# A change to a kernel

A Trainium2 kernel in raw Bass for eight cores. Each change is traced through the code before it is run; then its result is given, and at the end why.

## The inputs

From the reference program:

~~~python
kernel_name = 'mk_seq_preln_d1_jaxref_2048_41bc7e'
def setup_inputs(seed: int = 0):
    np.random.seed(seed)
    _w = jnp.asarray
    def _L0_attn_setup():
        import jax, jax.numpy as jnp
        import numpy as np
        B, S, DIM = (2, 2048, 2048)
        H, HD = (16, 128)
        WIN = 512
        ROPE_BASE = 10000.0
        INIT_STD = 0.02
        def _rope(x, cos, sin):
            x1 = x[..., 0::2]
            x2 = x[..., 1::2]
            c = cos[None, None]
            s = sin[None, None]
            r1 = x1 * c - x2 * s
            r2 = x1 * s + x2 * c
            return jnp.stack([r1, r2], axis=-1).reshape(x.shape)
        key = jax.random.key(seed)
        ks = jax.random.split(key, 5)
        x = jax.random.normal(ks[0], (B, S, DIM), dtype=jnp.float32)
        Wq = jax.random.normal(ks[1], (DIM, DIM), dtype=jnp.float32) * INIT_STD
        Wk = jax.random.normal(ks[2], (DIM, DIM), dtype=jnp.float32) * INIT_STD
        Wv = jax.random.normal(ks[3], (DIM, DIM), dtype=jnp.float32) * INIT_STD
        Wo = jax.random.normal(ks[4], (DIM, DIM), dtype=jnp.float32) * INIT_STD
        return {'x': x, 'Wq': Wq, 'Wk': Wk, 'Wv': Wv, 'Wo': Wo}
    _L0_attn_in = _L0_attn_setup()
    def _L0_ffn_setup():
        import jax, jax.numpy as jnp
        import numpy as np
        key = jax.random.key(seed)
        k1, k2, k3, k4, k5 = jax.random.split(key, 5)
        B, L, H, N = (2, 2048, 2048, 8192)
        x = jax.random.normal(k1, (B, L, H), dtype=jnp.float32)
        W0 = jax.random.normal(k2, (N, H), dtype=jnp.float32) * (1.0 / np.sqrt(H))
        bias0 = jax.random.normal(k3, (N,), dtype=jnp.float32) * 0.02
        W1 = jax.random.normal(k4, (H, N), dtype=jnp.float32) * (1.0 / np.sqrt(N))
        bias1 = jax.random.normal(k5, (H,), dtype=jnp.float32) * 0.02
        return {'x': x, 'W0': W0, 'bias0': bias0, 'W1': W1, 'bias1': bias1}
    _L0_ffn_in = _L0_ffn_setup()
    _d = {
        "L0_attn_x": _L0_attn_in["x"],
        "L0_attn_Wq": _L0_attn_in["Wq"],
        "L0_attn_Wk": _L0_attn_in["Wk"],
        "L0_attn_Wv": _L0_attn_in["Wv"],
        "L0_attn_Wo": _L0_attn_in["Wo"],
        "L0_ffn_W0": _L0_ffn_in["W0"],
        "L0_ffn_bias0": _L0_ffn_in["bias0"],
        "L0_ffn_W1": _L0_ffn_in["W1"],
        "L0_ffn_bias1": _L0_ffn_in["bias1"],
    }
    _x0 = _d["L0_attn_x"]
    _d["L0_attn_x"] = jax.random.normal(jax.random.fold_in(jax.random.key(seed), 1), (2, 8192, 2048), dtype=_x0.dtype)
    del _x0
    return _d
~~~

## The kernel

This version passes the check below. Parts that the changes do not touch are left out, as marked.

~~~python
import numpy as np
import ml_dtypes
from contextlib import ExitStack
import concourse.bass as bass
import concourse.mybir as mybir
from concourse.bass_utils import run_bass_kernel_spmd
F32 = mybir.dt.float32
F16 = mybir.dt.float16
BF16 = mybir.dt.bfloat16
AF = mybir.ActivationFunctionType
OP = mybir.AluOpType
AX = mybir.AxisListType
BF = ml_dtypes.bfloat16
B, S, D, H, HD, WIN = 2, 8192, 2048, 16, 128, 512
TOWN = 2048
CTX = TOWN + WIN
NI = D // 128
NT0 = CTX // 128
DFF = 8192
SCALE = float(HD) ** -0.5
NEGM = -1.0e9
EPS = 1e-5
DMA_SCRATCH = 8192
NPROJ = 224
NWO = 64
NQ = 4 * (NPROJ + NWO)
NSTEP = 256
NGRP = 64
NPAIR = 72
def item(i):
    u, r = divmod(i, 28)
    if r < 4:
        return u, 0, "kkvv"[r], r % 2
    b, r = divmod(r - 4, 6)
    return u, b + 1, "kkqqvv"[r], r % 2
def pair_of(i):
    u, r = divmod(i, 28)
    if r < 4:
        return 9 * u
    b, r = divmod(r - 4, 6)
    return 9 * u + 1 + 2 * b + r // 2
def step(s):
    u, r = divmod(s, 32)
    return u, 1 + r // 8, (r // 4) % 2, r % 4
def table(keys):
    t = {}
    for n, q in keys:
        t.setdefault(q, []).append(n)
    return t
S_KEY = [44 + (7 * s) // 2 + max(0, 16 - s // 4) for s in range(NSTEP)]
T_KEY = [k + 4 for k in S_KEY]
G_KEY = [T_KEY[4 * g + 3] + (14 if g < 56 else 8) for g in range(NGRP)]
V_KEY = [k + 4 for k in G_KEY]
PAIR_LAST = [i for i in range(NPROJ) if item(i)[2] != "v" and item(i)[3] == 1]
R_KEY = [4 * i + 7 for i in PAIR_LAST]
TR_KEY = ([-20, -15, -10, -5] + [4 * t for t in range(8)]
          + [32, 37, 42, 47, 52, 58, 64, 70])
def wq(t):
    return 4 * NPROJ + 16 * t
T_S = table(enumerate(S_KEY))
T_T = table(enumerate(T_KEY))
T_G = table(enumerate(G_KEY))
T_V = table(enumerate(V_KEY))
T_M = table((s, k + 1) for s, k in enumerate(S_KEY))
T_X = table((s, k + 2) for s, k in enumerate(S_KEY))
T_N = table((s, k + 3) for s, k in enumerate(S_KEY))
T_O = table((g, k + 2) for g, k in enumerate(V_KEY))
T_OST = table((g, k + 3) for g, k in enumerate(V_KEY))
T_EV = table((i, 4 * i + 4) for i in range(NPROJ))
T_RM = table(enumerate(R_KEY))
T_RA = table((r, k + 1) for r, k in enumerate(R_KEY))
T_TR = table(enumerate(TR_KEY))
T_TE = table((t, k + 2) for t, k in enumerate(TR_KEY))
T_ST = table((t, k - 5) for t, k in enumerate(TR_KEY))
T_NM = table((t, k - 4) for t, k in enumerate(TR_KEY))
T_LN = table((t, k - 3) for t, k in enumerate(TR_KEY))
T_YA = table((w, 4 * (NPROJ + w) + 4) for w in range(NWO))
T_YS = table((w, 4 * (NPROJ + w) + 5) for w in range(NWO))
T_NM2 = table((t, wq(t) + (22 if t < 15 else 18)) for t in range(16))
T_LN2 = table((t, wq(t) + (23 if t < 15 else 19)) for t in range(16))
T_YST = table((t, wq(t) + (20 if t < 15 else 18)) for t in range(16))
T_LST = table((t, wq(t) + (27 if t < 15 else 20)) for t in range(16))
T_XL = table((t, max(wq(t) - 28, 0 if t == 0 else 4 * NPROJ + 1))
             for t in range(16))
T_LL = table((t, max(wq(t) + 34, 4 * NPROJ + 70 + 4 * t)) for t in range(8))
T_TSUM = table((p, 4 * (NPROJ + 51) + 6 * p) for p in range(4))
T_W0S = table([(0, 4 * (NPROJ + 58))])
Q0, Q1 = -26, NQ + 32
F2U = []
def visits(op, group, p0, p1):
    F2U.extend((op, t, p0, p1 - p0) for t in group)
GA, GB = (0, 1, 2, 3), (4, 5, 6, 7)
for _op, (_g, _h) in enumerate(((GA, GB), (GB, GA))):
    _o = 32 * _op
    for (_a, _b), _v in zip(((0, 6), (6, 12), (12, 20), (20, 26)), range(4)):
# ... lines 96 to 99 left out
NPOS = 64
F2_FIRST = [min(u for u, (o, t, p, n) in enumerate(F2U) if p <= q < p + n)
            for q in range(NPOS)]
F2_LAST = [max(u for u, (o, t, p, n) in enumerate(F2U) if p <= q < p + n)
           for q in range(NPOS)]
F2_T0 = {(o, t): min(u for u, x in enumerate(F2U) if x[:2] == (o, t))
         for o in range(2) for t in range(8)}
F2_T1 = {(o, t): max(u for u, x in enumerate(F2U) if x[:2] == (o, t))
         for o in range(2) for t in range(8)}
F2_ORD = {x: n for n, x in enumerate(sorted(F2_T1, key=lambda x: F2_T1[x]))}
OUT_AT = {}
for _x in sorted(F2_T1, key=lambda x: F2_T1[x]):
# ... lines 112 to 115 left out
for _q in range(NW1, NPOS):
    _u = max(min(_u + 1, F2_FIRST[_q] - 4), F2_LAST[_q - NW1])
    W1_LOAD.setdefault(_u, []).append(_q)
    W1S_MID.setdefault(min(_u + 2, F2_FIRST[_q] - 1), []).append(_q)
Y_ADD, Y_NEXT = {}, {}
for _op in range(2):
    for _t in range(8):
        _vis = [u for u, x in enumerate(F2U) if x[:2] == (_op, _t)]
        _v = _t % 3
        Y_ADD.setdefault(_vis[_v] + 1, []).append((_op, _t))
        Y_NEXT[_op, _t] = _vis[_v + 1]
def build_nc():
    nc = bass.Bass("TRN2", target_bir_lowering=False,
                   dynamic_dma_scratch_size=DMA_SCRATCH)
    def dram_in(name, shape, dtype=F32):
        return nc.dram_tensor(name, shape, dtype, kind="ExternalInput").ap()
    def dram_tmp(name, shape, dtype):
        return nc.dram_tensor(name, shape, dtype, kind="Internal").ap()
    x_ctx = dram_in("x_ctx", [CTX, D])
    wqkv = dram_in("wqkv", [8 * 3 * 4 * 128, 1024])
    wo_l = dram_in("wo_l", [4 * 128, 8192])
    w0_l = dram_in("w0_l", [16 * 128, 8192])
    w1_l = dram_in("w1_l", [64 * 128, 2048])
    bias0_t = dram_in("bias0_t", [128, 64])
    bias1_r = dram_in("bias1_r", [1, D])
    cc_in = dram_in("cc", [128, CTX], F16)
    ss_in = dram_in("ss", [128, CTX], F16)
    mrow_in = dram_in("mrow", [1, 128], BF16)
    one_in = dram_in("one", [1, 32], BF16)
    idh_in = dram_in("idh", [128, 128], F16)
    mgt_in = dram_in("mgt", [128, 128], F16)
    mle_in = dram_in("mle", [128, 128], F16)
    pm_in = dram_in("pm", [128, 128], mybir.dt.uint8)
    o_sp = dram_tmp("o_sp", [4 * 128, 16 * 512], F16)
    y_sp = dram_tmp("y_sp", [TOWN, D], F32)
    l2_sp = dram_tmp("l2_sp", [TOWN, D], F16)
    g_sp = dram_tmp("g_sp", [8 * 128, 32 * 640], F16)
    out = nc.dram_tensor("out", [TOWN, D], F32, kind="ExternalOutput").ap()
    FB = (nc.sbuf_base + 31) // 32 * 32
    def at(name, shape, dt, off):
        return nc.alloc_sbuf_tensor_at(name, shape, dt, offset=FB + off)
    ln1T = [at(f"ln1T{b}", [128, 8192], F16, 16384 * b) for b in range(5)]
    wb = [[at(f"wb{j}{k}", [128, 4096], F16, 81920 + 24576 * j + 8192 * n)
           for n, k in enumerate("kvq")] for j in range(2)]
    xb = [at(f"xb{j}", [128, D], F32, 106496 + 8192 * j) for j in range(3)]
    kr = [at(f"kr{b}", [128, 1024], F16, 131072 + 2048 * b) for b in range(5)]
    vr = [at(f"vr{b}", [128, 1024], F16, 141312 + 2048 * b) for b in range(5)]
    qr = [at(f"qr{b}", [128, 1024], F16, 151552 + 2048 * b) for b in range(4)]
    ccs = at("ccs", [128, CTX], F16, 159744)
    sss = at("sss", [128, CTX], F16, 164864)
    pb = [at(f"pb{j}", [128, 512], F16, o) for j, o in enumerate(
        [169984 + 1024 * j for j in range(4)] + [188416, 189440]
        + [218112, 219136])]
    pt = [at(f"pt{j}", [128, 2048], F16, o)
          for j, o in enumerate((174080, 178176, 212992))]
    ptb = [at(f"ptb{j}", [128, 512], F16, o)
           for j, o in enumerate((182272, 183296, 217088))]
    ost = [at(f"ost{j}", [128, 512], F16, 184320 + 1024 * j) for j in range(4)]
    eb = [at(f"er{j}", [128, 1024], F16, 190464 + 2048 * j) for j in range(3)]
    es = [at(f"es{j}", [128, 1024], F16, 196608 + 2048 * j) for j in range(3)]
    lnb = [at(f"lnb{j}", [128, D], F16, 202752 + 4096 * j) for j in range(2)]
    wo = [at(f"wo{c}", [128, 8192], F16, 16384 * c) for c in range(4)]
    oT = [at("oT0", [128, 8192], F16, 81920), at("oT1", [128, 8192], F16, 114688)]
    yb = [at(f"yb{j}", [128, D], F32, o) for j, o in
          enumerate((98304, 106496, 65536, 73728))]
    xop = [at("xop0", [128, 7 * 4096], F16, 131072),
           at("xop1", [128, 7 * 4096], F16, 0)]
    w0r = [at(f"w0r{j}", [128, 16 * 512], F16, 81920 + 16384 * j)
           for j in range(3)]
    w0s = [at("w0s0", [128, 3 * 1024], F16, 196608),
           at("w0s1", [128, 3 * 1024], F16, 57344)]
    ts1 = at("ts1", [128, 512], F32, 212992)
    tac = at("tac", [128, 512], F32, 215040)
    tcc = at("tcc", [128, 512], F32, 217088)
    gst = [at("gst0", [128, 4 * 640], F16, 188416),
           at("gst1", [128, 4 * 640], F16, 202752)]
    b1t = at("b1t", [128, 1024], F32, 73728)
    aq = [at(f"aq{j}", [128, 8 * 640], F16, o)
          for j, o in enumerate((120832, 77824, 88064))]
    asum = [[at(f"as{j}{i}", [128, 1024], F16, 188416 + 4096 * j + 2048 * i)
             for i in range(2)] for j in range(2)]
    w1s = [at(f"w1s{j}", [128, 7 * 512], F16, o) for j, o in enumerate(
        [131072 + 7168 * j for j in range(8)] + [98304, 105472, 196608, 203776])]
    ebuf = [at(f"eb{j}", [128, 2048], F32, 8192 * (j - 1) if j else 112640)
            for j in range(8)]
    qa = [at(f"qa{j}", [128, 512], F32, 57344 + 2048 * j) for j in range(8)]
    u3t = [at(f"u3t{j}", [128, 512], F32, 212992 + 2048 * j) for j in range(2)]
    idh = at("idh_s", [128, 128], F16, 210944)
    mgt = at("mgt_s", [128, 128], F16, 211200)
    mle = at("mle_s", [128, 128], F16, 211456)
    pm = at("pm_s", [128, 128], mybir.dt.uint8, 211712)
    mrow = at("mrow_s", [1, 128], BF16, 211840)
    one = at("one_s", [1, 32], BF16, 212096)
    bias0_s = at("bias0_s", [128, 64], F32, 212160)
    stats = at("stats", [128, 48], F32, 212416)
    sm = at("sm", [128, 28], F32, 212608)
    aggr, rstd, nmr = sm[:, 0:4], sm[:, 4:6], sm[:, 6:8]
    rstdl, nmean, eps_t = sm[:, 8:10], sm[:, 10:12], sm[:, 12:13]
    sums, nmax, rec = sm[:, 16:20], sm[:, 20:24], sm[:, 24:28]
    ctx = ExitStack()
    with ctx:
        pk = ctx.enter_context(nc.psum_tensor("pk", [128, 3072], F32))
        ptr = [ctx.enter_context(nc.psum_tensor(f"ptr{j}", [128, 1024], F16))
               for j in range(2)]
        fs = {n: ctx.enter_context(nc.semaphore(n)) for n in (
            "sCst", "sRec", "sEps", "sTab", "sMsk", "sBn", "sAg", "sRs", "sNm", "sLn", "sTr",
            "sTe0", "sTe1", "sItem", "sEv", "sRm", "sRope", "sS", "sPc",
            "sMax", "sExp", "sNorm", "sG", "sPV", "sO", "sYe",
            "sXt", "sB0", "sW0S", "sF1P", "sF1E",
            "sF1A", "sGsum", "sGst0", "sGst1", "sAS", "sW1S", "sF2P",
            "sF2E", "sFork", "sB1L", "sFin")}
        def sems(name, n):
            return [ctx.enter_context(nc.semaphore(f"{name}{j}"))
                    for j in range(n)]
        sX, sXp = sems("sX", 3), sems("sXp", 3)
        sWK, sWV, sWQ = sems("sWK", 2), sems("sWV", 2), sems("sWQ", 2)
        sPT, sOst, sOT, sWo = sems("sPT", 8), sems("sOst", 4), sems("sOT", 4), sems("sWo", 4)
        sXw, sYs, sLs, sXd = sems("sXw", 4), sems("sYs", 4), sems("sLs", 2), sems("sXd", 2)
        sW0L, sW1L, sA = sems("sW0L", 3), sems("sW1L", NW1), sems("sA", 3)
        sY, sOut = sems("sY", 8), sems("sOut", 8)
        def sc_bank(s):
            return pk[:, (s % 2) * 512:(s % 2) * 512 + 512]
        def dg_part(s):
            return pk[:, 1024 + (s % 4) * 128:1024 + (s % 4) * 128 + 128]
        def pj_bank(i):
            c = (3, 5)[i % 2] * 512
            return pk[:, c:c + 512]
        pv_bank = pk[:, 2048:2560]
        def pe_transpose(tn, t, r):
            if r == 0:
                tn.wait_ge(fs["sLn"], t + 1)
                if t == 0:
                    tn.wait_ge(fs["sCst"], 16)
            if t >= 1:
                tn.wait_ge(fs["sTe1" if r else "sTe0"], t)
            ins = None
            for j in range(8):
                ins = tn.transpose(
                    ptr[r][:, j * 128:(j + 1) * 128],
                    lnb[t % 2][:, (8 * r + j) * 128:(8 * r + j + 1) * 128],
                    idh[:])
            ins.then_inc(fs["sTr"], 1)
        def pe_proj(tn, i, q):
            u, b, kind, half = item(i)
            w = wb[u % 2]["kvq".index(kind)]
            if q == 0:
                if i >= 2:
                    tn.wait_ge(fs["sEv"], i - 1)
# ... lines 264 to 312 left out
        def pe_scores(tn, s):
# ... lines 314 to 317 left out
            if s == 0:
                tn.wait_ge(fs["sMsk"], 5 * 16)
            if s >= 2:
                tn.wait_ge(fs["sExp"], s - 1)
# ... lines 322 to 343 left out
            if h == 0:
                tn.wait_ge(fs["sEv"], 28 * u + 6 * b + 4)
            ins = None
            for qc in range(4):
                for j in range(5):
                    kt = qc + j
                    v = vr[b - 1 + kt // 4]
                    c = (kt % 4) * 256 + h * 128
                    if j < 4:
                        p = pt[g % 3][:, qc * 512 + j * 128:
                                      qc * 512 + (j + 1) * 128]
                    else:
                        p = ptb[g % 3][:, qc * 128:(qc + 1) * 128]
                    ins = tn.matmul(pv_bank[:, qc * 128:(qc + 1) * 128],
                                    v[:, c:c + 128], p,
                                    start=(j == 0), stop=(j == 4))
            ins.then_inc(fs["sPV"], 1)
        def act_rstd(sc, n):
            j = n % 2
            sc.wait_ge(fs["sNm"], n + 1)
            sc.activation(rstdl[:, j:j + 1], aggr[:, 2 * j + 1:2 * j + 2],
                          AF.Ln, bias=eps_t).then_inc(fs["sRs"], 1)
            sc.wait_ge(fs["sRs"], 3 * n + 1)
            sc.activation(rstd[:, j:j + 1], rstdl[:, j:j + 1], AF.Exp,
                          scale=-0.5).then_inc(fs["sRs"], 1)
            sc.wait_ge(fs["sRs"], 3 * n + 2)
            sc.activation(nmr[:, j:j + 1], nmean[:, j:j + 1], AF.Identity,
                          scale=rstd[:, j:j + 1]).then_inc(fs["sRs"], 1)
            sc.wait_ge(fs["sRs"], 3 * n + 3)
        def act_norm(sc, t):
            act_rstd(sc, t)
            if t >= 2:
                sc.wait_ge(fs["sTr"], 2 * t - 2)
            sc.activation(lnb[t % 2][:], xb[t % 3][:], AF.Identity,
                          scale=rstd[:, t % 2:t % 2 + 1],
                          bias=nmr[:, t % 2:t % 2 + 1]).then_inc(fs["sLn"], 1)
        def ln1_dst(t, r):
            b, j = divmod(t, 4)
            return ln1T[b][:, :].rearrange("p (k c) -> p k c", k=16)[
                :, 8 * r:8 * r + 8, j * 128:(j + 1) * 128]
        def act_tevac(sc, t):
            sc.wait_ge(fs["sTr"], 2 * t + 2)
            sc.copy(ln1_dst(t, 1), ptr[1][:, :].rearrange(
                "p (k c) -> p k c", k=8)).then_inc(fs["sTe1"], 1)
        def act_item(sc, i):
            u, b, kind, half = item(i)
            sc.wait_ge(fs["sItem"], i + 1)
            if kind == "v":
                if u >= 1:
                    sc.wait_ge(fs["sPV"], 8 * (u - 1) + min(2 * b + 2, 8))
                dst = vr[b][:, half * 512:(half + 1) * 512]
                sc.copy(dst, pj_bank(i)).then_inc(fs["sEv"], 1)
            else:
                r = pair_of(i)
                if r >= 3:
                    sc.wait_ge(fs["sRope"], r - 2)
                dst = eb[r % 3][:, half * 512:(half + 1) * 512]
                sc.activation(dst, pj_bank(i), AF.Copy,
                              scale=SCALE if kind == "q" else 1.0
                              ).then_inc(fs["sEv"], 1)
        def act_exp(sc, s):
            sc.wait_ge(fs["sMax"], s + 1)
            if s >= 4:
                sc.wait_ge(fs["sNorm"], s - 3)
            if s >= 8:
                sc.wait_ge(sPT[s % 8], 16 * (s // 8))
            j = s % 4
            sc.activation(pb[s % 8][:], sc_bank(s), AF.Exp,
                          bias=nmax[:, j:j + 1], accum_out=sums[:, j:j + 1]
                          ).then_inc(fs["sExp"], 1)
        def act_out(sc, g):
            sc.wait_ge(fs["sPV"], g + 1)
            if g >= 4:
                sc.wait_ge(sOst[g % 4], 16 * (g // 4))
            sc.copy(ost[g % 4][:], pv_bank).then_inc(fs["sO"], 1)
        def act_norm2(sc, t):
            act_rstd(sc, NT0 + t)
            if t >= 2:
                sc.wait_ge(sLs[t % 2], 16 * (t // 2))
            sc.activation(lnb[t % 2][:], yb[t % 4][:], AF.Identity,
                          scale=rstd[:, t % 2:t % 2 + 1],
                          bias=nmr[:, t % 2:t % 2 + 1]).then_inc(fs["sLn"], 1)
        def dve_stats(v, n, k, src):
            if k == 0 and n >= 2:
                v.wait_ge(fs["sLn"], n - 1)
            c = (n % 2) * 24 + k * 6
            v.bn_stats(stats[:, c:c + 6], src).then_inc(fs["sBn"], 1)
        def dve_chain(v, n):
            j = n % 2
            v.wait_ge(fs["sBn"], 4 * n + 4)
            v.bn_aggr(aggr[:, 2 * j:2 * j + 2], stats[:, 24 * j:24 * j + 24]
                      ).then_inc(fs["sAg"], 1)
            v.wait_ge(fs["sAg"], n + 1)
            v.tensor_scalar(nmean[:, j:j + 1], aggr[:, 2 * j:2 * j + 1],
                            -1.0, None, OP.mult).then_inc(fs["sNm"], 1)
        def dve_tevac(v, t):
            v.wait_ge(fs["sTr"], 2 * t + 1)
            v.tensor_copy(ln1_dst(t, 0), ptr[0][:, :].rearrange(
                "p (k c) -> p k c", k=8)).then_inc(fs["sTe0"], 1)
        def rope_cols(r):
            u, n = divmod(r, 9)
            b = (n + 1) // 2
            return u, b, n > 0 and n % 2 == 0
        def dve_rope_mul(v, r):
            u, b, isq = rope_cols(r)
            v.wait_ge(fs["sEv"], PAIR_LAST[r] + 1)
            if r == 0:
                v.wait_ge(fs["sTab"], 32)
            e = eb[r % 3][:, :].rearrange("p (h c) -> p h c", h=2)
            w = es[r % 3][:, :].rearrange("p (h c) -> p h c", h=2)
            cb = ccs[:, b * 512:(b + 1) * 512].unsqueeze(1).broadcast_to(
                [128, 2, 512])
            sb = sss[:, b * 512:(b + 1) * 512].unsqueeze(1).broadcast_to(
                [128, 2, 512])
            v.tensor_tensor(w[0:64], e[64:128], sb[64:128], OP.mult
                            ).then_inc(fs["sRm"], 1)
            v.tensor_tensor(w[64:128], e[0:64], sb[0:64], OP.mult
                            ).then_inc(fs["sRm"], 1)
            v.wait_ge(fs["sRm"], 3 * r + 2)
            v.tensor_tensor(e, e, cb, OP.mult).then_inc(fs["sRm"], 1)
        def dve_rope_add(v, r):
            u, b, isq = rope_cols(r)
            v.wait_ge(fs["sRm"], 3 * r + 3)
            if u >= 1:
                n = 8 * b if isq else min(8 * b + 8, 32)
                v.wait_ge(fs["sS"], 32 * (u - 1) + n)
            dst = qr[b - 1] if isq else kr[b]
            v.tensor_tensor(dst[:], eb[r % 3][:], es[r % 3][:], OP.add
                            ).then_inc(fs["sRope"], 1)
        def dve_merge(v, s):
            v.wait_ge(fs["sS"], s + 1)
            bank = sc_bank(s)
            v.copy_predicated(bank[:, 0:128], pm[:], dg_part(s)
                              ).then_inc(fs["sPc"], 1)
        def dve_max(v, s):
            v.wait_ge(fs["sPc"], s + 1)
            v.tensor_reduce(nmax[:, s % 4:s % 4 + 1], sc_bank(s), AX.X, OP.max,
                            negate=True).then_inc(fs["sMax"], 1)
        def dve_pnorm(v, s):
            j = s % 4
            v.wait_ge(fs["sExp"], s + 1)
            v.reciprocal(rec[:, j:j + 1], sums[:, j:j + 1]
                         ).then_inc(fs["sRec"], 1)
            v.wait_ge(fs["sRec"], s + 1)
            v.tensor_scalar(pb[s % 8][:], pb[s % 8][:], rec[:, j:j + 1], None,
                            OP.mult).then_inc(fs["sNorm"], 1)
        def dve_tri(v, g):
            for s in range(4 * g, 4 * g + 4):
                v.wait_ge(sPT[s % 8], 16 * (s // 8 + 1))
            src = pt[g % 3][:, :].rearrange("p (q c) -> p q c", q=4)[:, :, 0:128]
            dst = ptb[g % 3][:, :].rearrange("p (q c) -> p q c", q=4)
            le = mle[:, :].unsqueeze(1).broadcast_to([128, 4, 128])
            gt = mgt[:, :].unsqueeze(1).broadcast_to([128, 4, 128])
            if g >= 3:
                v.wait_ge(fs["sPV"], g - 2)
            v.tensor_tensor(dst, src, le, OP.mult).then_inc(fs["sG"], 1)
            v.wait_ge(fs["sG"], 2 * g + 1)
            v.tensor_tensor(src, src, gt, OP.mult).then_inc(fs["sG"], 1)
        def dve_yadd(v, w):
            t, c = divmod(w, 4)
            v.wait_ge(fs["sItem"], NPROJ + w + 1)
            if c == 0:
                v.wait_ge(sXw[t % 4], 16 * (t // 4 + 1))
            y = yb[t % 4][:, c * 512:(c + 1) * 512]
            v.tensor_tensor(y, y, pj_bank(NPROJ + w), OP.add
                            ).then_inc(fs["sYe"], 1)
        def dve_ystat(v, w):
            t, c = divmod(w, 4)
            v.wait_ge(fs["sYe"], w + 1)
            dve_stats(v, NT0 + t, c, yb[t % 4][:, c * 512:(c + 1) * 512])
        def sp_ptrans(sp, s):
            g, qc = divmod(s, 4)
            sp.wait_ge(fs["sNorm"], s + 1)
            if qc == 0 and g >= 3:
                sp.wait_ge(fs["sPV"], g - 2)
            sp.dma_start_transpose(
                pt[g % 3][:, qc * 512:(qc + 1) * 512].rearrange(
                    "p (j c) -> p j c", j=4), pb[s % 8][:]
            ).then_inc(sPT[s % 8], 16)
        def sp_ostore(s, g):
            u, b, h, _ = step(4 * g)
            s.wait_ge(fs["sO"], g + 1)
            c = (2 * u + h) * 512
            s.dma_start(o_sp[(b - 1) * 128:b * 128, c:c + 512], ost[g % 4][:]
                        ).then_inc(sOst[g % 4], 16)
        def pool_oload(s, b, part):
            g = (48 if part == 0 else 56) + 2 * (b - 1)
            for gg in (g, g + 1):
                s.wait_ge(sOst[gg % 4], 16 * (gg // 4 + 1))
            if part == 0:
                s.wait_ge(fs["sItem"], (196, 224, 240, 256)[b - 1])
            c0, c1 = (0, 14 * 512) if part == 0 else (14 * 512, 8192)
            s.dma_start(oT[(b - 1) % 2][:, c0:c1],
                        o_sp[(b - 1) * 128:b * 128, c0:c1]
                        ).then_inc(sOT[2 * part + (b - 1) % 2], 16)
        def sp_xload(s, t):
            if t < 4:
                s.wait_ge(fs["sItem"], 196 if t == 0 else 224)
            else:
                s.wait_ge(sYs[t % 4], 16 * (t // 4))
                s.wait_ge(fs["sLn"], NT0 + t - 3)
            s.dma_start(yb[t % 4][:],
                        x_ctx[WIN + t * 128:WIN + (t + 1) * 128, :]
                        ).then_inc(sXw[t % 4], 16)
        def sp_ystore(s, t):
            s.wait_ge(fs["sYe"], 4 * t + 4)
            s.dma_start(y_sp[t * 128:(t + 1) * 128, :], yb[t % 4][:]
                        ).then_inc(sYs[t % 4], 16)
        def sp_l2store(s, t):
            s.wait_ge(fs["sLn"], NT0 + t + 1)
            s.dma_start(l2_sp[t * 128:(t + 1) * 128, :], lnb[t % 2][:]
                        ).then_inc(sLs[t % 2], 16)
        def load_l2(s, t):
            s.wait_ge(sLs[t % 2], 16 * (t // 2 + 1))
            for r in range(2):
                s.dma_start_transpose(
                    x_dst(t, r), l2_sp[t * 128:(t + 1) * 128,
                                       r * 1024:(r + 1) * 1024]
                ).then_inc(sXd[t // 8], 16)
        def bank(u, which):
            c = ((u % 2) * 3 + "XYZ".index(which)) * 512
            return pk[:, c:c + 512]
        def xblk(tp, blk):
            return xop[tp][:, blk * 4096:(blk + 1) * 4096]
        B11, B12, B21, B22, T1, T2, T4 = range(7)
        T3 = B12
        def w0raw(u, kh, nh):
            g = u // 2
            return w0r[g % 3][:, :].rearrange(
                "p (k n) -> p k n", n=512)[
                :, kh * 8:(kh + 1) * 8,
                (u % 2) * 256 + nh * 128:(u % 2) * 256 + (nh + 1) * 128]
        def w0sum(u, i):
            return w0s[u % 2][:, i * 1024:(i + 1) * 1024].rearrange(
                "p (k n) -> p k n", n=128)
        def gblk(u, blk):
            return gst[u % 2][:, :].rearrange(
                "p (i b c) -> p i b c", b=5, c=128)[:, :, blk, :]
# ... lines 582 to 584 left out
        def ablk(u, blk):
            nk = F2U[u][3]
            return aq[u % 3][:, 0:nk * 640].rearrange(
                "p (k b c) -> p k b c", b=5, c=128)[:, :, blk, :]
        def asblk(u, i):
            nk = F2U[u][3]
            return asum[u % 2][i][:, 0:nk * 128].rearrange(
                "p (k c) -> p k c", c=128)
        def alhs(u, blk, k):
            if blk >= S2:
                return asum[u % 2][blk - S2][:, k * 128:(k + 1) * 128]
            c = k * 640 + blk * 128
            return aq[u % 3][:, c:c + 128]
        def w1blk(pos, blk, n=1):
            return w1s[pos % NW1][:, blk * 512:(blk + n) * 512]
        def eacc(t8, i, n=1):
            return ebuf[t8][:, i * 512:(i + n) * 512]
# ... lines 602 to 605 left out
        def load_a(s, u):
            op, t8, p0, nk = F2U[u]
            st = p0 - 32 * op
            s.dma_start(aq[u % 3][:, 0:nk * 640].rearrange(
                "p (m c) -> p m c", c=640),
                gv[t8, :, st:st + nk, :]).then_inc(sA[u % 3], 16)
        def add_y(g, op, t8):
            g.dma_start(
                ebuf[t8][:, 0:2048].rearrange("p (h o) -> p h o", h=2),
                yv[t8 // 4, t8 % 4, :, :, op * 1024:(op + 1) * 1024],
                accum_op=OP.add).then_inc(sY[t8], 16)
        def load_b1(s, op):
            s.dma_start(b1t[:], bias1_r[0:1, op * 1024:(op + 1) * 1024
                                        ].partition_broadcast(128)
                        ).then_inc(fs["sB1L"], 16)
        def store_o(s, op, t8):
            s.wait_ge(fs["sFin"], 2 * (F2_ORD[op, t8] + 1))
            s.dma_start(
                ov[t8 // 4, t8 % 4, :, :, op * 1024:(op + 1) * 1024],
                ebuf[t8][:, 0:2048].rearrange("p (h o) -> p h o", h=2)
            ).then_inc(sOut[t8], 16)
        def load_w1(g, pos):
            g.dma_start(w1blk(pos, 0, 4), w1_l[pos * 128:(pos + 1) * 128, :]
                        ).then_inc(sW1L[pos % NW1], 16)
        def load_w0(g, gi, kq):
            n = gi % 16
            g.dma_start(w0r[gi % 3][:, kq * 4096:(kq + 1) * 4096],
                        w0_l[n * 128:(n + 1) * 128, kq * 4096:(kq + 1) * 4096]
                        ).then_inc(sW0L[gi % 3], 16)
        def f1_prod(tn, u, which, first, lhs, rhs_blk, last):
            tp = u // 32
            ins = None
            for k in range(8):
                ins = tn.matmul(
                    bank(u, which), lhs[:, k, :],
                    xblk(tp, rhs_blk)[:, k * 512:(k + 1) * 512],
                    start=(first and k == 0), stop=(k == 7),
                    skip_group_check=not first)
            ins.then_inc(fs["sF1P"], 1)
# ... lines 645 to 671 left out
        def f2_bank(u, which):
            if which == "V":
                return ptr[u % 2][:, :].bitcast(F32)
            return bank(u, which)
        def f2_prod(tn, u, which, first, lblk, bblk, last):
            op, t8, p0, nk = F2U[u]
            ins = None
            for k in range(nk):
                ins = tn.matmul(
                    f2_bank(u, which), alhs(u, lblk, k),
                    w1blk(p0 + k, bblk),
                    start=(first and k == 0), stop=(last and k == nk - 1),
                    skip_group_check=True)
            ins.then_inc(fs["sF2P"], 1)
        def f2_unit(tn, u):
# ... lines 687 to 691 left out
            else:
                tn.wait_ge(fs["sF1A"], 5 * (NU1 - 2 + u) + 2)
                tn.wait_ge(fs["sTe0"], NT0)
                tn.wait_ge(fs["sTe1"], NT0)
            f2_prod(tn, u, "X", True, A11, B11, False)
            f2_prod(tn, u, "V", True, S1, T1, True)
# ... lines 698 to 720 left out
        def f1_gelu(sc, u, blk_, src, n):
            sc.activation(gblk(u, blk_),
                          src.rearrange("p (i c) -> p i c", c=128),
                          AF.Gelu, bias=bias0_s[:, n:n + 1]
                          ).then_inc(fs["sF1A"], 1)
        def x_dst(t, r):
            tp, tt = divmod(t, 8)
            b = (B11, B12, B21, B22)[2 * r + tt // 4]
            c = (tt % 4) * 128
            return xblk(tp, b).rearrange(
                "p (k s) -> p k s", k=8)[:, :, c:c + 128]
# ... lines 732 to 750 left out
        def f1_gsum(v, u):
            v.wait_ge(fs["sF1A"], 5 * u + 5)
            v.tensor_add(gblk(u, S1), gblk(u, A21), gblk(u, A22)
                         ).then_inc(fs["sGsum"], 1)
            v.tensor_sub(gblk(u, S3), gblk(u, A11), gblk(u, A21)
                         ).then_inc(fs["sGsum"], 1)
        def f2_asum(v, u):
            v.wait_ge(sA[u % 3], 16 * (u // 3 + 1))
            v.tensor_sub(asblk(u, 0), ablk(u, S1), ablk(u, A11)
                         ).then_inc(fs["sAS"], 1)
            v.wait_ge(fs["sAS"], 2 * u + 1)
            v.tensor_sub(asblk(u, 1), ablk(u, A12), asblk(u, 0)
                         ).then_inc(fs["sAS"], 1)
# ... lines 764 to 808 left out
                v.wait_ge(fs["sB1L"], 16 * (op + 1))
            else:
                v.tensor_add(q, q, f2_bank(u, "V")).then_inc(fs["sF2E"], 1)
                if u == Y_NEXT[op, t8]:
                    v.wait_ge(sY[t8], 16 * (op + 1))
            for pos in W1S_MID.get(u, ()):
                f2_wsum(v, pos)
            for pe, acc, bk in ((4, C11, "X"), (5, C22, "U3"), (6, C12, "Y"),
                                (7, C21, "Z")):
                c = eacc(t8, acc)
                if bk == "U3":
                    v.wait_ge(fs["sFork"], 3 * u + 3)
                    src = u3t[u % 2][:]
                else:
                    v.wait_ge(fs["sF2P"], n + pe)
                    src = f2_bank(u, bk)
                if first:
                    h = 512 * (acc % 2)
                    v.tensor_add(c, b1t[:, h:h + 512], src
                                 ).then_inc(fs["sF2E"], 1)
                else:
                    v.tensor_add(c, c, src).then_inc(fs["sF2E"], 1)
                if bk == "X" and u + 1 < NU2:
                    f2_asum(v, u + 1)
            if last:
                v.wait_ge(fs["sF2E"], 5 * u + 5)
                for acc in (C12, C22):
                    c = eacc(t8, acc)
                    v.tensor_add(c, c, q).then_inc(fs["sFin"], 1)
        with nc.Block() as blk:
            @blk.sync
            def _(s):
                s.dma_start(idh[:], idh_in).then_inc(fs["sCst"], 16)
                for t in range(3):
                    s.dma_start(xb[t][:], x_ctx[t * 128:(t + 1) * 128, :]
                                ).then_inc(sX[t], 16)
                s.dma_start(ccs[:], cc_in).then_inc(fs["sTab"], 16)
                s.dma_start(sss[:], ss_in).then_inc(fs["sTab"], 16)
                s.dma_start(pm[:], pm_in).then_inc(fs["sMsk"], 16)
                s.dma_start(mgt[:], mgt_in).then_inc(fs["sMsk"], 16)
                s.dma_start(mle[:], mle_in).then_inc(fs["sMsk"], 16)
                s.dma_start(mrow[:], mrow_in).then_inc(fs["sMsk"], 16)
                s.dma_start(one[:], one_in).then_inc(fs["sMsk"], 16)
                s.dma_start(bias0_s[:], bias0_t).then_inc(fs["sB0"], 16)
                for q in range(Q0, Q1):
                    for n in T_T.get(q, ()):
                        sp_ptrans(s, n)
                    for g in T_OST.get(q, ()):
                        sp_ostore(s, g)
                    for t in T_XL.get(q, ()):
                        sp_xload(s, t)
                    for t in T_YST.get(q, ()):
                        sp_ystore(s, t)
                    for t in T_LST.get(q, ()):
                        sp_l2store(s, t)
                    for t in T_LL.get(q, ()):
                        if t == 0:
                            s.wait_ge(fs["sRope"], NPAIR)
                            s.wait_ge(fs["sPV"], NGRP)
                        load_l2(s, t)
                s.wait_ge(fs["sYe"], NWO)
                for u in range(NU1):
                    tp, m = divmod(u, 32)
                    if 1 <= u < 9:
                        load_l2(s, 7 + u)
                    s.wait_ge(fs["sGsum"], 2 * (u + 1))
                    s.dma_start(
                        gv[4 * tp:4 * tp + 4, :, m, :].rearrange("i p c -> p i c"),
                        gst[u % 2][:, :].rearrange("p (i c) -> p i c", i=4)
                    ).then_inc(fs["sGst0" if u % 2 == 0 else "sGst1"], 16)
                    if u == 61:
                        s.wait_ge(fs["sGst0"], 16 * 28)
                        s.wait_ge(fs["sGst1"], 16 * 28)
                        s.wait_ge(fs["sF1P"], 7 * 60)
                        s.wait_ge(fs["sW0S"], 4 * 60)
                        load_a(s, 0)
                    if u == 62:
                        s.wait_ge(fs["sF1P"], 7 * 62)
                        s.wait_ge(fs["sW0S"], 4 * 62)
                        load_a(s, 1)
                        load_a(s, 2)
                        s.wait_ge(fs["sGst0"], 16 * 32)
                        load_b1(s, 0)
                s.wait_ge(fs["sGst0"], 16 * 32)
                s.wait_ge(fs["sGst1"], 16 * 32)
                for u in range(NU2 - 3):
                    s.wait_ge(fs["sF2P"], 7 * (u + 1))
                    load_a(s, u + 3)
                    if u == 10:
                        s.wait_ge(fs["sF2E"], 5 * 8)
                        load_b1(s, 1)
                for t8 in range(8):
                    s.wait_ge(sOut[t8], 32)
            @blk.gpsimd
            def _(g):
                def load_w(u, k, sm):
                    for kg in range(4):
                        n = ((u * 3 + "kvq".index(k)) * 4 + kg) * 128
                        g.dma_start(
                            wb[u % 2]["kvq".index(k)][
                                :, kg * 1024:(kg + 1) * 1024],
                            wqkv[n:n + 128, :]).then_inc(sm[u % 2], 16)
                def load_x(t):
                    g.wait_ge(fs["sLn"], t - 2)
                    g.dma_start(xb[t % 3][:], x_ctx[t * 128:(t + 1) * 128, :]
                                ).then_inc(sXp[t % 3], 16)
                load_w(0, "k", sWK)
                load_w(0, "v", sWV)
                for t in range(3, NT0):
                    load_x(t)
                    if t == 5:
                        load_w(0, "q", sWQ)
                g.wait_ge(fs["sLn"], NT0)
                for u in range(1, 8):
                    if u >= 2:
                        g.wait_ge(fs["sItem"], 28 * (u - 1))
                    load_w(u, "k", sWK)
                    load_w(u, "v", sWV)
                    load_w(u, "q", sWQ)
                pool_oload(g, 1, 0)
                for c in range(4):
                    g.wait_ge(fs["sItem"], 200 + 6 * c)
                    g.dma_start(wo[c][:], wo_l[c * 128:(c + 1) * 128, :]
                                ).then_inc(sWo[c], 16)
                    if c == 2:
                        pool_oload(g, 1, 1)
                for b in range(2, 5):
                    pool_oload(g, b, 0)
                    pool_oload(g, b, 1)
                g.wait_ge(fs["sItem"], NPROJ + 48)
                load_w0(g, 0, 0)
                load_w0(g, 0, 1)
                g.wait_ge(fs["sLn"], NT0 + 13)
                g.wait_ge(sYs[0], 64)
                load_w0(g, 1, 0)
                g.wait_ge(fs["sLn"], NT0 + 14)
                g.wait_ge(sYs[1], 64)
                load_w0(g, 1, 1)
                g.wait_ge(fs["sItem"], NPROJ + NWO)
                load_w0(g, 2, 0)
                load_w0(g, 2, 1)
                for gi in range(3, 32):
                    g.wait_ge(fs["sF1P"], 7 * 2 * (gi - 2))
                    g.wait_ge(fs["sW0S"], 4 * 2 * (gi - 2))
# ... lines 953 to 974 left out
            def _(tn):
                for q in range(Q0, NQ):
                    for t in T_TR.get(q, ()):
                        pe_transpose(tn, t, 0)
                        pe_transpose(tn, t, 1)
                    if 0 <= q < 4 * NPROJ:
                        pe_proj(tn, q // 4, q % 4)
                    elif q >= 4 * NPROJ:
                        pe_wo(tn, q // 4 - NPROJ, q % 4)
                    for s in T_S.get(q, ()):
                        pe_scores(tn, s)
                    for g in T_V.get(q, ()):
                        pe_pv(tn, g)
                for u in range(NU1):
                    f1_unit(tn, u)
                for u in range(NU2):
                    f2_unit(tn, u)
            @blk.scalar
            def _(sc):
                sc.wait_ge(fs["sEps"], 1)
                for q in range(Q0, Q1):
                    for t in T_LN.get(q, ()):
                        act_norm(sc, t)
                    for t in T_TE.get(q, ()):
                        act_tevac(sc, t)
                    for i in T_EV.get(q, ()):
                        act_item(sc, i)
                    for s in T_X.get(q, ()):
                        act_exp(sc, s)
                    for g in T_O.get(q, ()):
                        act_out(sc, g)
                    for t in T_LN2.get(q, ()):
                        act_norm2(sc, t)
                sc.wait_ge(fs["sB0"], 16)
                for u in range(NU1):
                    m = u % 32
                    if u >= 1:
                        sc.wait_ge(fs["sF1A"], 5 * u)
                    sc.wait_ge(fs["sF1P"], 7 * u + 1)
                    sc.copy(ts1[:], bank(u, "X")).then_inc(fs["sF1A"], 1)
                    if u == 1:
                        sc.wait_ge(sLs[0], 16 * 8)
                        sc.wait_ge(sLs[1], 16 * 8)
                    if u >= 2:
                        sc.wait_ge(fs["sGst0" if u % 2 == 0 else "sGst1"],
                                   16 * (u // 2))
                    sc.wait_ge(fs["sF1P"], 7 * u + 4)
                    f1_gelu(sc, u, A11, bank(u, "X"), 2 * m)
                    sc.wait_ge(fs["sF1E"], 5 * u + 3)
                    f1_gelu(sc, u, A22, tcc[:], 2 * m + 1)
                    sc.wait_ge(fs["sF1E"], 5 * u + 4)
                    f1_gelu(sc, u, A12, tac[:], 2 * m + 1)
                    sc.wait_ge(fs["sF1E"], 5 * u + 5)
                    f1_gelu(sc, u, A21, ts1[:], 2 * m)
                for u in range(NU2):
                    f2_forks(sc, u)
                    for op, t8 in OUT_AT.get(u, ()):
                        store_o(sc, op, t8)
            @blk.vector
            def _(v):
                v.memset(eps_t, EPS).then_inc(fs["sEps"], 1)
                for q in range(Q0, Q1):
                    for t in T_TE.get(q, ()):
                        dve_tevac(v, t)
                    for t in T_ST.get(q, ()):
                        if t < 3:
                            v.wait_ge(sX[t], 16)
                        else:
                            v.wait_ge(sXp[t % 3], 16 * (t // 3))
                        for k in range(4):
                            dve_stats(v, t, k, xb[t % 3][:, k * 512:(k + 1) * 512])
                    for t in T_NM.get(q, ()):
                        dve_chain(v, t)
                    for s in T_M.get(q, ()):
                        dve_merge(v, s)
                        dve_max(v, s)
                    for s in T_N.get(q, ()):
                        dve_pnorm(v, s)
                    for r in T_RM.get(q, ()):
                        dve_rope_mul(v, r)
                    for r in T_RA.get(q, ()):
                        dve_rope_add(v, r)
                    for g in T_G.get(q, ()):
                        dve_tri(v, g)
                    for w in T_YA.get(q, ()):
                        dve_yadd(v, w)
                    for w in T_YS.get(q, ()):
                        dve_ystat(v, w)
                    for t in T_NM2.get(q, ()):
                        dve_chain(v, NT0 + t)
                    for part in T_TSUM.get(q, ()):
                        if part == 0:
                            for j in range(4):
                                v.wait_ge(sOst[j], 16 * 16)
                        x_tsum(v, 0, part)
                    if q in T_W0S:
                        f1_wsum(v, 0, 0)
                        f1_wsum(v, 0, 1)
                v.wait_ge(fs["sItem"], NPROJ + NWO)
                for u in range(NU1):
                    if u + 1 < NU1:
                        f1_wsum(v, u + 1, 0)
                    v.wait_ge(fs["sF1P"], 7 * u + 2)
                    v.wait_ge(fs["sF1A"], 5 * u + 1)
# ... lines 1079 to 1108 left out
def _host_prep(inputs):
# ... lines 1110 to 1121 left out
    def unit_cols(wt):
        return wt.reshape(4, 4, 128, 8, 256).transpose(3, 0, 2, 1, 4).reshape(
            8, 4, 128, 1024)
# ... lines 1125 to 1143 left out
    def per_core_inputs(core):
# ... lines 1145 to 1152 left out
        xc = np.ascontiguousarray(xc)
        pos = np.maximum(np.arange(r0, r0 + CTX), 0).astype(np.float32)
        inv = (1.0 / (10000.0 ** (np.arange(0, HD, 2, dtype=np.float32) / HD))
               ).astype(np.float32)
# ... lines 1157 to 1161 left out
        mrow = np.full((1, 128), NEGM if q == 0 else 0.0, np.float32).astype(BF)
        return dict(x_ctx=xc, wqkv=wqkv, wo_l=wo_l, w0_l=w0_l, w1_l=w1_l,
                    bias0_t=bias0_t, bias1_r=bias1_r,
                    cc=np.ascontiguousarray(cc), ss=np.ascontiguousarray(ss),
                    mrow=mrow, one=one, idh=idh, mgt=mgt, mle=mle, pm=pm)
    return [per_core_inputs(c) for c in range(8)]
def kernel(**inputs):
    in_maps = _host_prep(inputs)
    nc = build_nc()
    res = run_bass_kernel_spmd(nc, in_maps, core_ids=list(range(8)))
    x = np.asarray(inputs["L0_attn_x"])
    full = np.empty((B, S, D), dtype=np.float32)
    for c in range(8):
        b, q = c // 4, c % 4
        full[b, q * TOWN:(q + 1) * TOWN, :] = res.results[c]["out"]
    return full
~~~

## The check

Each version is built for the chip and then run in the instruction-level simulator with its race detector on. The run must end, and the outputs must be finite and agree with the reference within bounds. A version can fail by a data race, a semaphore race, a deadlock, NaN or inf, wrong values, a read of memory that it has not written, or a refusal by the build. The simulator fills memory that was never written with NaN and refuses most reads of bytes that still belong to an earlier tile.

## Change 1, to the kernel above

~~~diff
--- before.py
+++ after.py
@@ -53,8 +53,12 @@
 V_KEY = [k + 4 for k in G_KEY]
 PAIR_LAST = [i for i in range(NPROJ) if item(i)[2] != "v" and item(i)[3] == 1]
 R_KEY = [4 * i + 7 for i in PAIR_LAST]
-TR_KEY = ([-20, -15, -10, -5] + [4 * t for t in range(8)]
-          + [32, 37, 42, 47, 52, 58, 64, 70])
+TR_KEY = [-20, -15, -10, -5, 5, 8, 11, 14,
+          25, 29, 33, 37, 42, 46, 50, 54, 58, 62, 66, 70]
+XB = [t % 4 for t in range(12)] + [t % 3 for t in range(8)]
+XB_USE = [XB[:t].count(XB[t]) for t in range(NT0)]
+XB_PREV = [max([p for p in range(t) if XB[p] == XB[t]], default=-1)
+           for t in range(NT0)]
 def wq(t):
     return 4 * NPROJ + 16 * t
 T_S = table(enumerate(S_KEY))
@@ -157,7 +161,8 @@
     ln1T = [at(f"ln1T{b}", [128, 8192], F16, 16384 * b) for b in range(5)]
     wb = [[at(f"wb{j}{k}", [128, 4096], F16, 81920 + 24576 * j + 8192 * n)
            for n, k in enumerate("kvq")] for j in range(2)]
-    xb = [at(f"xb{j}", [128, D], F32, 106496 + 8192 * j) for j in range(3)]
+    xb = [at(f"xb{j}", [128, D], F32, o)
+          for j, o in enumerate((106496, 114688, 122880, 174080))]
     kr = [at(f"kr{b}", [128, 1024], F16, 131072 + 2048 * b) for b in range(5)]
     vr = [at(f"vr{b}", [128, 1024], F16, 141312 + 2048 * b) for b in range(5)]
     qr = [at(f"qr{b}", [128, 1024], F16, 151552 + 2048 * b) for b in range(4)]
@@ -218,7 +223,7 @@
         ptr = [ctx.enter_context(nc.psum_tensor(f"ptr{j}", [128, 1024], F16))
                for j in range(2)]
         fs = {n: ctx.enter_context(nc.semaphore(n)) for n in (
-            "sCst", "sRec", "sEps", "sTab", "sMsk", "sBn", "sAg", "sRs", "sNm", "sLn", "sTr",
+            "sCst", "sRec", "sEps", "sTab", "sTab2", "sMsk", "sBn", "sAg", "sRs", "sNm", "sLn", "sTr",
             "sTe0", "sTe1", "sItem", "sEv", "sRm", "sRope", "sS", "sPc",
             "sMax", "sExp", "sNorm", "sG", "sPV", "sO", "sYe",
             "sXt", "sB0", "sW0S", "sF1P", "sF1E",
@@ -227,7 +232,7 @@
         def sems(name, n):
             return [ctx.enter_context(nc.semaphore(f"{name}{j}"))
                     for j in range(n)]
-        sX, sXp = sems("sX", 3), sems("sXp", 3)
+        sX, sXp = sems("sX", 4), sems("sXp", 4)
         sWK, sWV, sWQ = sems("sWK", 2), sems("sWV", 2), sems("sWQ", 2)
         sPT, sOst, sOT, sWo = sems("sPT", 8), sems("sOst", 4), sems("sOT", 4), sems("sWo", 4)
         sXw, sYs, sLs, sXd = sems("sXw", 4), sems("sYs", 4), sems("sLs", 2), sems("sXd", 2)
@@ -374,7 +379,7 @@
             act_rstd(sc, t)
             if t >= 2:
                 sc.wait_ge(fs["sTr"], 2 * t - 2)
-            sc.activation(lnb[t % 2][:], xb[t % 3][:], AF.Identity,
+            sc.activation(lnb[t % 2][:], xb[XB[t]][:], AF.Identity,
                           scale=rstd[:, t % 2:t % 2 + 1],
                           bias=nmr[:, t % 2:t % 2 + 1]).then_inc(fs["sLn"], 1)
         def ln1_dst(t, r):
@@ -449,6 +454,8 @@
             v.wait_ge(fs["sEv"], PAIR_LAST[r] + 1)
             if r == 0:
                 v.wait_ge(fs["sTab"], 32)
+            if r == 3:
+                v.wait_ge(fs["sTab2"], 32)
             e = eb[r % 3][:, :].rearrange("p (h c) -> p h c", h=2)
             w = es[r % 3][:, :].rearrange("p (h c) -> p h c", h=2)
             cb = ccs[:, b * 512:(b + 1) * 512].unsqueeze(1).broadcast_to(
@@ -516,6 +523,8 @@
             sp.wait_ge(fs["sNorm"], s + 1)
             if qc == 0 and g >= 3:
                 sp.wait_ge(fs["sPV"], g - 2)
+            if s == 0:
+                sp.wait_ge(fs["sLn"], 12)
             sp.dma_start_transpose(
                 pt[g % 3][:, qc * 512:(qc + 1) * 512].rearrange(
                     "p (j c) -> p j c", j=4), pb[s % 8][:]
@@ -839,17 +848,25 @@
             @blk.sync
             def _(s):
                 s.dma_start(idh[:], idh_in).then_inc(fs["sCst"], 16)
-                for t in range(3):
+                for t in range(4):
                     s.dma_start(xb[t][:], x_ctx[t * 128:(t + 1) * 128, :]
                                 ).then_inc(sX[t], 16)
-                s.dma_start(ccs[:], cc_in).then_inc(fs["sTab"], 16)
-                s.dma_start(sss[:], ss_in).then_inc(fs["sTab"], 16)
+                s.wait_ge(sX[2], 16)
+                s.dma_start(ccs[:, 0:1024], cc_in[:, 0:1024]
+                            ).then_inc(fs["sTab"], 16)
+                s.dma_start(sss[:, 0:1024], ss_in[:, 0:1024]
+                            ).then_inc(fs["sTab"], 16)
                 s.dma_start(pm[:], pm_in).then_inc(fs["sMsk"], 16)
                 s.dma_start(mgt[:], mgt_in).then_inc(fs["sMsk"], 16)
                 s.dma_start(mle[:], mle_in).then_inc(fs["sMsk"], 16)
                 s.dma_start(mrow[:], mrow_in).then_inc(fs["sMsk"], 16)
                 s.dma_start(one[:], one_in).then_inc(fs["sMsk"], 16)
                 s.dma_start(bias0_s[:], bias0_t).then_inc(fs["sB0"], 16)
+                s.wait_ge(sXp[3], 16)
+                s.dma_start(ccs[:, 1024:CTX], cc_in[:, 1024:CTX]
+                            ).then_inc(fs["sTab2"], 16)
+                s.dma_start(sss[:, 1024:CTX], ss_in[:, 1024:CTX]
+                            ).then_inc(fs["sTab2"], 16)
                 for q in range(Q0, Q1):
                     for n in T_T.get(q, ()):
                         sp_ptrans(s, n)
@@ -909,14 +926,15 @@
                                 :, kg * 1024:(kg + 1) * 1024],
                             wqkv[n:n + 128, :]).then_inc(sm[u % 2], 16)
                 def load_x(t):
-                    g.wait_ge(fs["sLn"], t - 2)
-                    g.dma_start(xb[t % 3][:], x_ctx[t * 128:(t + 1) * 128, :]
-                                ).then_inc(sXp[t % 3], 16)
+                    g.wait_ge(fs["sLn"], XB_PREV[t] + 1)
+                    g.dma_start(xb[XB[t]][:], x_ctx[t * 128:(t + 1) * 128, :]
+                                ).then_inc(sXp[XB[t]], 16)
                 load_w(0, "k", sWK)
+                g.wait_ge(sX[2], 16)
                 load_w(0, "v", sWV)
-                for t in range(3, NT0):
+                for t in range(4, NT0):
                     load_x(t)
-                    if t == 5:
+                    if t == 7:
                         load_w(0, "q", sWQ)
                 g.wait_ge(fs["sLn"], NT0)
                 for u in range(1, 8):
@@ -1037,12 +1055,12 @@
                     for t in T_TE.get(q, ()):
                         dve_tevac(v, t)
                     for t in T_ST.get(q, ()):
-                        if t < 3:
+                        if t < 4:
                             v.wait_ge(sX[t], 16)
                         else:
-                            v.wait_ge(sXp[t % 3], 16 * (t // 3))
+                            v.wait_ge(sXp[XB[t]], 16 * XB_USE[t])
                         for k in range(4):
-                            dve_stats(v, t, k, xb[t % 3][:, k * 512:(k + 1) * 512])
+                            dve_stats(v, t, k, xb[XB[t]][:, k * 512:(k + 1) * 512])
                     for t in T_NM.get(q, ()):
                         dve_chain(v, t)
                     for s in T_M.get(q, ()):
~~~

### Trace

1. The diff, hunk by hunk.
 - TR_KEY gets new keys. New tables XB, XB_USE and XB_PREV give slot, earlier-use count and previous tile for NT0 = 2560/128 = 20 tiles.
 - `xb` gains a fourth buffer at 174080, 8192 bytes.
 - Semaphore sTab2 is added, and sX and sXp go from 3 to 4.
 - act_norm reads `xb[XB[t]]`.
 - dve_rope_mul waits sTab2 at r == 3.
 - sp_ptrans waits sLn >= 12 at s == 0.
 - The sync prologue makes four x loads, waits sX[2], loads table columns 0:1024, waits sXp[3], and loads columns 1024:CTX.
 - The gpsimd prologue waits sX[2] before the v weights, uses new load_x waits for t = 4..19, and loads the q weights after t == 7.
 - DVE stats wait on sX for t < 4, else on sXp[XB[t]] at 16*XB_USE[t].

2. Table lengths. TR_KEY has 8 + 12 = 20 entries. XB is 0,1,2,3 three times, then 0,1,2,0,1,2,0,1: also 20. Slot 0 holds tiles 0,4,8,12,15,18; slot 1 holds 1,5,9,13,16,19; slot 2 holds 2,6,10,14,17; slot 3 holds 3,7,11. The first key used is TR_KEY[0]-5 = -25, inside Q0 = -26, so no tile is dropped.

3. Do the counts agree? The first use of each slot is signalled on sX, the rest on sXp. t=4: XB_USE 1, wait sXp[0] >= 16, the first increment. t=11: XB_USE 2, sXp[3] >= 32, given by loads 7 and 11. t=12: XB_USE 3, wait 48, given by loads 4, 8, 12. t=19: slot 1 uses 1,5,9,13,16 make 5, wait 80, given by loads 5,9,13,16,19. Each wait equals the whole total up to its own load.

4. Can a load overwrite a tile still being read? `g.wait_ge(fs["sLn"], XB_PREV[t] + 1)`: t=4 waits 1; t=12 has previous tile 8, waits 9; t=15 has 12, waits 13; t=19 has 16, waits 17. sLn reaches p+1 when act_norm(p) finishes. That norm follows sNm >= p+1, which follows sBn >= 4p+4, so the DVE reads of tile p are over too. The same chain shows the earlier load on that sXp had landed in full, so two DMAs never fill one semaphore together. The Trainium skill's DMA page warns of exactly that sharing; here the warning does not bite.

5. The new buffer covers 174080..182272. pt0 is 174080..178176, pt1 is 178176..182272, ptb0 begins at 182272 and pb3 ends at 174080. Who writes pt0 or pt1 first? `sp_ptrans` for s = 0, then s = 4. SP waits sLn >= 12 before issuing s = 0, and tile 11 is the last in slot 3. Later transposes are issued by the same sequencer after that wait. dve_tri and the PV products read after sPT. xop0 also covers these bytes; its fills belong to the later phase, after the attention writes. The overlap closes on `sp.wait_ge(fs["sLn"], 12)`.

6. Can that wait hang? T_KEY[0] = 44+16+4 = 64 and norm 11 sits at ACT key 34. Norm 11 needs load 11 (Pool, sLn >= 8), DVE stats at key 32 and transposes of tile 9 at 29. None needs an SP transpose, so there is no cycle.

7. SP prologue. `s.wait_ge(sX[2], 16)` waits on a load issued just above. `s.wait_ge(sXp[3], 16)` waits on load 7, which needs sLn >= 4. Norms 0..3 need sX, sEps and transposes 0 and 1; those need sCst, issued first on SP. The Pool needs sX[2], then loads 4, 5, 6 with sLn >= 1, 2, 3. No table or mask stands in the chain. Load 11 may raise sXp[3] to 32 before SP looks, but load 11 is ordered behind load 7's landing, so the value 16 can come only from load 7.

8. Table halves. Rope pair r has b = (n+1)//2: r=0 gives 0, r=1 and 2 give 1, r=3 gives 2. Columns for b = 0,1 are 0:1024, covered by sTab >= 32 from two DMAs. b=2 starts at column 1024, and `if r == 3` waits sTab2 >= 32, also the total of two. DVE keeps that order for r > 3. PAIR_LAST[3] = 11, key 51, well after SP's issue, which depends only on sLn >= 4.

9. Transpose schedule. Is each block ready before its projections? Item i begins at q = 4i. Block 1 starts at item 4, q=16; tiles 4..7 are at 5,8,11,14, evacuated at 7,10,13,16. Block 2 starts at q=40; tiles 8..11 at 25,29,33,37, evacuated by 39. Block 3 at q=64: last tile 54. Block 4 at q=88: last tile 70. At q=16, DVE and ACT evacuate tile 7 first, before `act_item(3)`, whose item PE finished at q=15. The waits in pe_proj are left out; whatever evacuated count they use for a block, the PE has issued its transposes earlier.

10. The tightest spacing is 3. PE tile 5 at q=8 waits sTe0 and sTe1 >= 5, made at key 7. Tile 6 at 11 waits on key 10. ACT norm 6 at key 8 needs sTr >= 10, tile 4 at q=5. Norm 7 at 11 needs tile 5 at 8. DVE stats 6 at key 6 needs sLn >= 5, norm 4 at key 2. Stats 7 at 9 needs norm 5 at key 5. Stats 5 at key 3 needs sLn >= 4, norm 3 at -8. All point backwards in key, and the waits that guard lnb, ptr, stats, aggr and rstd are unchanged and count tiles, not keys. For the second group: stats 12 at 37 needs norm 10 at 30; load 15 needs norm 12 at 39 and is wanted at 49.

11. q weights: issued after load_x(7), which needs sLn >= 4, and before load_x(8). First q item is 6, q=24. PE can stall there only on a DMA already reachable. Loads 8 and on need sLn >= 5 and do not hold the q weights back. load_w(1), which reuses bytes 106496..131072, still waits sLn >= NT0, covering slots 0..2.

12. Semaphores grow by three, to roughly 120 named ones, against the skill's 256 per core. The new DMAs are plain column slices with matching shapes and dtypes.

13. The riskiest new access is the slot 3 tile laid over pt0 and pt1, closed by the sLn >= 12 wait ahead of the first transpose. Next is the split table, closed at r == 3. No printed line leaves an open race or cycle; what remains is the left-out wait in pe_proj. The forecast is a pass.

Verdict before the run: it passes the check (chance of passing: 90 in 100).

### Result

The version passed the check. It also gave the right result on a Trainium2 chip.

## Why change 1 passed

A near version failed with a semaphore race:

~~~text
SemaphoreRace: DVE (I-23036) waits for semaphore $103 sTab >= 32, which can be met by SP (I-178) (incremented it to 16), SP (I-179) (incremented it to 32) and also by SP (I-187) (incremented it to 48), SP (I-188) (incremented it to 64): on hardware the wait may pass after either.
~~~

From that version to this one:

~~~diff
--- before.py
+++ after.py
@@ -224,5 +224,5 @@
                for j in range(2)]
         fs = {n: ctx.enter_context(nc.semaphore(n)) for n in (
-            "sCst", "sRec", "sEps", "sTab", "sMsk", "sBn", "sAg", "sRs", "sNm", "sLn", "sTr",
+            "sCst", "sRec", "sEps", "sTab", "sTab2", "sMsk", "sBn", "sAg", "sRs", "sNm", "sLn", "sTr",
             "sTe0", "sTe1", "sItem", "sEv", "sRm", "sRope", "sS", "sPc",
             "sMax", "sExp", "sNorm", "sG", "sPV", "sO", "sYe",
@@ -456,5 +456,5 @@
                 v.wait_ge(fs["sTab"], 32)
             if r == 3:
-                v.wait_ge(fs["sTab"], 64)
+                v.wait_ge(fs["sTab2"], 32)
             e = eb[r % 3][:, :].rearrange("p (h c) -> p h c", h=2)
             w = es[r % 3][:, :].rearrange("p (h c) -> p h c", h=2)
@@ -865,7 +865,7 @@
                 s.wait_ge(sXp[3], 16)
                 s.dma_start(ccs[:, 1024:CTX], cc_in[:, 1024:CTX]
-                            ).then_inc(fs["sTab"], 16)
+                            ).then_inc(fs["sTab2"], 16)
                 s.dma_start(sss[:, 1024:CTX], ss_in[:, 1024:CTX]
-                            ).then_inc(fs["sTab"], 16)
+                            ).then_inc(fs["sTab2"], 16)
                 for q in range(Q0, Q1):
                     for n in T_T.get(q, ()):
~~~

The weakest point is the rope table split. `dve_rope_mul` waits `v.wait_ge(fs["sTab"], 32)` at r == 0 for columns 0:1024. Nothing makes SP hold the 1024:CTX loads until DVE has passed that wait, or until the first-half loads have landed: SP waits only for `sXp[3]`, that is for x tile 7.

In the near version those two loads also incremented sTab. The message says so: the wait for 32 can be met by SP (I-178) and (I-179), the first halves, and also by (I-187) and (I-188), which took the count to 48 and 64. The rule comes from the message and from the Trainium skill's DMA page. A DMA's 16 counts arrive per engine, so counts of a later DMA can fill an earlier wait, and rope could read first-half columns that have not landed.

Here the second halves carry `.then_inc(fs["sTab2"], 16)`. Each semaphore gains exactly 32 in total, so `sTab >= 32` means that both first-half loads (ccs and sss) have landed, and `sTab2 >= 32` means the same for both second-half loads. The pair order gives b = 0, 1, 1, 2, so r == 3 is the first read at column 1024 or above.

The other new overlap is xb slot 3 on pt0 and pt1. It holds by `sp.wait_ge(fs["sLn"], 12)`, since tile 11 is its last tenant.

The trace in hindsight. The forecast was right. Step 8 decided it: it gives each half its own total of two DMAs and finds r == 3 as the first second-half read. It does not name the shared-count hazard there, though step 4 tests that hazard for sXp. Steps 3 to 5 close the new slot, and steps 6, 7 and 10 close the waits. Step 9 rests on the unprinted waits of pe_proj; the run found no fault there, and the chip result was right.

To carry over. When one load is split into parts that are waited for at different points, check that every increment a wait does not count is ordered after that wait or after the increments it counts, or that the later part has its own semaphore.
